# A change to a kernel

A Trainium2 kernel in raw Bass. Each change is traced through the code before it is run; then its result is given, and at the end why.

## The inputs

The reference program's inputs, by name, type and shape:

~~~text
x: float32 [32, 256, 64]
adj: float32 [256, 256]
L0_gnn_weight: float32 [320, 64]
L0_gnn_bias: float32 [64]
L1_gnn_Wh: float32 [8, 64, 128]
L1_gnn_bh: float32 [8, 128]
L1_gnn_W_out: float32 [1024, 64]
L1_gnn_b_out: float32 [64]
~~~

## The kernel

This version passes the check below. Parts that the changes do not touch are left out, as marked.

~~~python
import concourse.bass as bass
from concourse import mybir
from contextlib import ExitStack
P = 128
NEG_INF = 1e16
SLOPE = 0.01
EPS = 1e-5
MIX = "mix"
SLOTS = [0, 1, 2, 3, 4, 5, 6, 7, MIX]
LAG = dict(y=0, y_hi=0, read=-1, y_lo=0, scores=2, values=2, weighted=1, mask=1, masked=2, shifted=2,
           transposed=4, exp=3, applied=5, reciprocal=5, normalised=4, mix_bias=7, back=6, part_hi=6,
           part_lo=7, projected=8, biased=7, leaky=8, mix_leaky=9, residual=9, out=9)
def graph_block(nc, x, adj, l0_w, l0_b, wh, bh, w_out, b_out, out):
    F32 = mybir.dt.float32
    F32R = mybir.dt.float32r
    ALU = mybir.AluOpType
    ACT = mybir.ActivationFunctionType
    AX = mybir.AxisListType
    B, N, K = x.shape
    HEADS, _, D = wh.shape
    T = N // P
    NM = l0_w.shape[0] // K
    CB = 8
    CHUNKS = B // CB
    PAIRS = CB // 2
    BK = CB * K
    ctx = ExitStack()
    with ctx:
        def sb(name, shape, dt=F32):
            return ctx.enter_context(nc.sbuf_tensor(name, shape, dt))
        def sem(name):
            return ctx.enter_context(nc.semaphore(name))
        bank = [ctx.enter_context(nc.psum_tensor(f"bank{i}", [P, 512], F32)) for i in range(8)]
# ... lines 34 to 50 left out
        xs = sb("xs", [P, B, T, K])
        hn = sb("hn", [P, 3, T, CB, K])
        sq = sb("sq", [P, T, CB, K])
        ln_sum = sb("ln_sum", [P, 2, CB * T])
        ln_mean = sb("ln_mean", [P, 2, CB * T])
        ln_var = sb("ln_var", [P, 2, CB * T])
        ln_eps = sb("ln_eps", [P, 2, CB * T])
        ln_rs = sb("ln_rs", [P, 2, CB * T])
        minus_half = sb("minus_half", [P, CB * T])
        pair_t = sb("pair_t", [P, 2, PAIRS, N])
        conv_cd = sb("conv_cd", [P, 2, T, BK])
        conv_c, conv_d = conv_cd[:, 0, :, :], conv_cd[:, 1, :, :]
        scratch = sb("scratch", [P, 2 * T * CB * 2 * K])
        z_two = scratch[:, :].rearrange("p (c t b r k) -> p c t b r k", c=2, t=T, b=CB, r=2)
        z = sb("z", [P, B, T, K + 1])
        zt_hi = sb("zt_hi", [P, B, N], F32R)
        zt_lo = sb("zt_lo", [P, B, N], F32R)
        u = sb("u", [P, 3, T, N])
        msk = scratch[:, 6 * T * N:7 * T * N].rearrange("p (t n) -> p t n", t=T)
        nv = scratch[:, 0:3 * T * N].rearrange("p (i t n) -> p i t n", i=3, t=T)
        nmax = sb("nmax", [P, 3, T])
        pt = scratch[:, 3 * T * N:6 * T * N].rearrange("p (i t n) -> p i t n", i=3, t=T)
        rs = sb("rs", [P, 3, T])
        pz = sb("pz", [P, 2, T, 2, K])
        y = sb("y", [P, 2, N], F32R)
        pzt = sb("pzt", [P, 2, N], F32R)
        cat_raw = sb("cat_raw", [D, 2, 2, N])
        cat = sb("cat", [D, 2, N])
        m_ht = sb("m_ht", [P, N])
        m_hi = sb("m_hi", [P, N], F32R)
        m_lo = sb("m_lo", [P, N], F32R)
        m_stack = sb("m_stack", [P, N], F32R)
        m_hv = sb("m_hv", [P, T, K + 1])
        m_pz = sb("m_pz", [P, T, K])
        m_o = sb("m_o", [P, T, K])
        m_l = sb("m_l", [P, T, K])
        Y, HV, SC, ST, AV, CT, WO, ZT = bank
        XT = [bank[0], bank[1], bank[6], bank[7]]
        s_ld_x = [sem(f"x_loaded{c}") for c in range(CHUNKS)]
        s_ld_adj = sem("adj_loaded")
        s_ld_l0 = sem("conv_weights_loaded")
        s_ld_w = sem("weights_loaded")
        s_ident0 = sem("ident_zeroed")
        s_const = sem("constants_ready")
        s_w_mix = sem("conv_weights_steps")
        s_negadj = sem("neg_adj_ready")
        s_adj_tp = sem("adj_transposed")
        s_adj_t = sem("adj_t_in_sbuf")
        s_ln_sum = sem("layernorm_sum")
        s_ln_m = sem("layernorm_mean")
        s_ln_sub = sem("layernorm_centred")
        s_ln_sq = sem("layernorm_squares")
        s_ln_var = sem("layernorm_variance")
# ... lines 104 to 108 left out
        s_pt = sem("pairs_transposed")
        s_pt_sb = sem("pairs_in_sbuf")
        s_c0 = sem("conv_first_product")
        s_c1 = sem("conv_second_product")
        s_c2 = sem("conv_third_product")
        s_cc = sem("conv_first_in_sbuf")
        s_cd = sem("conv_second_in_sbuf")
        s_x1 = sem("x1_ready")
        s_two = sem("layernorm_doubled")
        s_xt = sem("graphs_transposed")
        s_xt_hi = sem("graphs_t_high")
        s_xt_lo = sem("graphs_t_low")
        s_wt = sem("head_weights_transposed")
        s_wt_sb = sem("head_weights_t_in_sbuf")
# ... lines 123 to 157 left out
        MIX_AT = SLOTS.index(MIX)
        class Slot:
            def __init__(self, r, at):
                self.kind, self.at = SLOTS[at], at
                self.is_mix = self.kind == MIX
                self.g = r - 1 if self.is_mix else r
                self.n = r * len(SLOTS) + at
                if type(r) is int and r == 0 and at < MIX_AT:
                    self.n = at + 1
                if type(r) is int and r == B:
                    self.n = r * len(SLOTS)
                self.r = r
                self.exists = type(self.g) is not int or 0 <= self.g < B
                self.mixes = self.g + 1
                if not self.is_mix:
                    self.heads = self.g * HEADS + (self.kind + 1)
                    self.pairs = self.g * (HEADS // 2) + (self.kind // 2 + 1)
                    self.half = self.kind // 2 % 2
                    self.odd = self.kind % 2
                    self.rows = slice(self.odd * K, (self.odd + 1) * K)
                    self.other_rows = slice((1 - self.odd) * K, (2 - self.odd) * K)
            def at_or_later(self, n):
                return type(self.g) is not int or self.n >= n
            def after(self, heads):
                return type(self.g) is not int or self.heads > heads
            def head_before(self, k):
                at = self.at
                while k:
                    at -= 1
                    if SLOTS[at] != MIX:
                        k -= 1
                return slot_at(self.r, at)
        def slot_at(b, at):
            while at < 0:
                at += len(SLOTS)
                b = b - 1
            while at >= len(SLOTS):
                at -= len(SLOTS)
                b = b + 1
            return Slot(b, at)
        def at_stage(b, p, stage):
            s = slot_at(b, p - LAG[stage])
            return s if s.exists else None
        def head_at(b, p, stage):
            s = at_stage(b, p, stage)
            return None if s is None or s.is_mix else s
        def mix_at(b, p, stage):
            s = at_stage(b, p, stage)
            return s if s is not None and s.is_mix else None
        def last_in_tile(b, p, stage):
            for back in (3, 6):
                s = slot_at(b, p - LAG[stage] - back)
                if s.exists:
                    return s
        def rounds(engine, body):
            body(0)
            body(1)
            with nc.Fori(2, B, engines=[engine]) as b:
                body(b)
            body(B)
            body(B + 1)
        def apart(eng):
            eng.sem_inc(s_apart, 1)
        def norm_number(which, c):
            order = [(1, 0), (1, 1), (1, 2)]
            for k in range(CHUNKS):
                order.append((2, k))
                if k + 3 < CHUNKS:
                    order.append((1, k + 3))
            return order.index((which, c))
        block = ctx.enter_context(nc.Block())
        @block.sync
        def _(sp):
            xv = x.rearrange("b (p t) k -> p b (t k)", t=T)
            xd = xs[:, :, :, :].rearrange("p b t k -> p b (t k)")
            for c in range(CHUNKS):
                sp.dma_start(xd[:, c * CB:(c + 1) * CB, :], xv[:, c * CB:(c + 1) * CB, :]).then_inc(s_ld_x[c], 16)
                if c == 0:
                    sp.dma_start(adj_raw[:, :, :], adj.rearrange("(p t) m -> p t m", t=T)).then_inc(s_ld_adj, 16)
            ov = out.rearrange("b (p t) k -> p b (t k)", t=T)
            def store(g):
                sp.wait_ge(m_y, g + 1)
                sp.dma_start(ov[:, bass.ds(g, 1), :], xd[:, bass.ds(g, 1), :]).then_inc(s_out, 16)
            with nc.Fori(0, B, engines=[mybir.EngineType.SP]) as g:
                store(g)
            sp.wait_ge(s_out, 16 * B)
        @block.gpsimd
        def _(pool):
# ... lines 246 to 251 left out
            pool.affine_select(out=ident[:, :], in_=ident[:, :], compare_op=ALU.not_equal, fill=1.0,
                               base=0, pattern=[[-1, P]], channel_multiplier=1).then_inc(s_const, 1)
            def squares(which, c):
                n = norm_number(which, c)
                pool.wait_ge(s_ln_sub, n + 1)
                if n >= 1:
                    pool.wait_ge(s_ln_var, n)
                here = hn[:, 2 if which == 2 else c % 2, :, :, :].rearrange("p t b k -> p (t b k)")
                pool.tensor_tensor(sq[:, :, :, :].rearrange("p t b k -> p (t b k)"), here, here, ALU.mult)\
                    .then_inc(s_ln_sq, 1)
            def power(which, c):
                pool.wait_ge(s_ln_eps, norm_number(which, c) + 1)
                pool.tensor_tensor(ln_rs[:, which - 1, :], ln_eps[:, which - 1, :], minus_half[:, :], ALU.pow)\
                    .then_inc(s_ln_rs, 1)
            def residual_bias(c):
                pool.wait_ge(s_ln_sub, norm_number(1, c) + 1)
                if c == 0:
                    pool.wait_ge(s_ld_l0, 3 * 16)
                here = xs[:, c * CB:(c + 1) * CB, :, :].rearrange("p b t k -> p (b t) k")
                pool.tensor_tensor(here, here, l0_bias[:, :].unsqueeze(1).broadcast_to([P, CB * T, K]),
                                   ALU.add).then_inc(s_xb, 1)
            pool.wait_ge(s_const, 5)
            for c in range(2):
                squares(1, c)
                power(1, c)
                residual_bias(c)
            squares(1, 2)
            for c in range(CHUNKS):
                if c + 2 < CHUNKS:
                    power(1, c + 2)
                    residual_bias(c + 2)
                squares(2, c)
                power(2, c)
                if c + 3 < CHUNKS:
                    squares(1, c + 3)
            def shift(b, p):
                s = at_stage(b, p, "shifted")
                if s is None:
                    return
                pool.wait_ge(a_nv, s.n)
                apart(pool)
                for t in range(T):
                    here = nv[:, s.at % 3, t, :]
                    last = pool.tensor_scalar(here, here, -1.0, nmax[:, s.at % 3, t:t + 1], ALU.mult, ALU.add)
                last.then_inc(a_dd, 1)
            def mix_bias(b, p):
                s = mix_at(b, p, "mix_bias")
                if s is not None:
                    pool.wait_ge(a_pz, s.n)
                    apart(pool)
                    pool.tensor_tensor(m_o[:, :, :], m_pz[:, :, :], out_b[:, :].unsqueeze(1).broadcast_to([P, T, K]),
                                       ALU.add).then_inc(m_bias, 1)
            def leaky(b, p):
                s = head_at(b, p, "leaky")
                if s is None:
                    return
                pool.wait_ge(h_cat, s.heads)
                if s.after(2):
                    pool.wait_ge(h_wo, s.heads - 2)
                apart(pool)
                pool.tensor_tensor(cat[:, s.odd, :], cat_raw[:, s.odd, 0, :], cat_raw[:, s.odd, 1, :],
                                   ALU.subtract).then_inc(h_lk, 1)
            def residual(b, p):
                s = mix_at(b, p, "residual")
                if s is not None:
                    pool.wait_ge(m_lk, s.mixes)
                    apart(pool)
                    here = xs[:, bass.ds(s.g, 1), :, :].rearrange("p b t k -> p (b t) k")
                    pool.tensor_tensor(here, m_l[:, :, :], here, ALU.add).then_inc(m_y, 1)
            def attend(b):
                for p in range(len(SLOTS)):
                    leaky(b, p)
                    mix_bias(b, p)
                    shift(b, p)
                    residual(b, p)
            rounds(mybir.EngineType.Pool, attend)
        @block.scalar
        def _(act):
            def pairs_to_sbuf(c):
                for i in range(2):
                    act.wait_ge(s_pt, 2 * c + i + 1)
                    if c >= 2 and i == 0:
                        act.wait_ge(s_c2, T * (c - 1))
                    act.activation(pair_t[:, c % 2, 2 * i:2 * i + 2, :].rearrange("p a n -> p (a n)"), bank[i][:, :],
                                   ACT.Copy).then_inc(s_pt_sb, 1)
            def first_to_sbuf(c):
                for t in range(T):
                    act.wait_ge(s_c0, T * c + t + 1)
                    if c >= 1 and t == 0:
                        act.wait_ge(s_c1, T * c)
                    act.activation(conv_c[:, t, :], bank[2 + t][:, :], ACT.Copy).then_inc(s_cc, 1)
            def second_to_sbuf(c):
                for t in range(T):
                    act.wait_ge(s_c1, T * c + t + 1)
                    if c >= 1 and t == 0:
                        act.wait_ge(s_c2, T * c)
                    act.activation(conv_d[:, t, :], bank[4 + t][:, :], ACT.Copy).then_inc(s_cd, 1)
            def doubled(c):
                act.wait_ge(s_z, T * (c + 1))
                if c >= 2:
                    act.wait_ge(s_xt, PAIRS * (c - 1))
                zc = z[:, c * CB:(c + 1) * CB, :, 0:K].rearrange("p b t k -> p t b k")
                for r in range(2):
                    act.activation(z_two[:, c % 2, :, :, r, :], zc, ACT.Copy).then_inc(s_two, 1)
            def graphs_high(c):
                for j in range(PAIRS):
                    i = c * PAIRS + j
                    act.wait_ge(s_xt, i + 1)
                    act.activation(zt_hi[:, 2 * i:2 * i + 2, :].rearrange("k b n -> k (b n)"), XT[j][:, :],
                                   ACT.Copy).then_inc(s_xt_hi, 1)
            lw = l0_w.rearrange("(m k) o -> k m o", k=K)
            for r in range(2):
                act.dma_start(l0_raw[r * K:(r + 1) * K, :, :], lw).then_inc(s_ld_l0, 16)
            act.dma_start(l0_bias[:, :], l0_b.partition_broadcast(P)).then_inc(s_ld_l0, 16)
            for r in range(2):
                act.dma_start(head_w[r * K:(r + 1) * K, :, :], wh.rearrange("h k d -> k h d")).then_inc(s_ld_w, 16)
            act.dma_start(head_b_rows[:, :], bh).then_inc(s_ld_w, 16)
            for r in range(2):
                act.dma_start(out_w[:, :, r, :], w_out.rearrange("(h d) o -> d h o", d=D)).then_inc(s_ld_w, 16)
            act.dma_start(out_b[:, :], b_out.partition_broadcast(P)).then_inc(s_ld_w, 16)
            act.wait_ge(s_const, 5)
            act.wait_ge(s_adj_tp, 1)
            act.activation(adj_t[:, :, :].rearrange("p t n -> p (t n)"), bank[0][:, :], ACT.Copy).then_inc(s_adj_t, 1)
            pairs_to_sbuf(0)
            first_to_sbuf(0)
            for c in range(CHUNKS):
                second_to_sbuf(c)
                if c + 1 < CHUNKS:
                    pairs_to_sbuf(c + 1)
                    first_to_sbuf(c + 1)
                if c >= 1:
                    doubled(c - 1)
                    graphs_high(c - 1)
            act.wait_ge(s_ld_w, 6 * 16)
            act.activation(head_hi[:, :, :], head_w[:, :, :], ACT.Copy).then_inc(s_w_hi, 1)
            act.wait_ge(s_wt, 1)
            for r in range(2):
                act.activation(head_wt[:, :, r, :], bank[4][:, :].rearrange("d (h k) -> d h k", h=HEADS),
                               ACT.Copy).then_inc(s_wt_sb, 1)
            act.activation(head_b[:, 0, :], bank[5][:, 0:HEADS], ACT.Copy)
            act.activation(head_b[:, 1, :], bank[5][:, 0:HEADS], ACT.Copy, scale=-SLOPE).then_inc(s_wt_sb, 1)
            act.wait_ge(s_gram, 1)
            act.activation(gram[:, :, :].rearrange("p h k -> p (h k)"), bank[2][:, :], ACT.Copy).then_inc(s_gram_hi, 1)
            doubled(CHUNKS - 1)
            graphs_high(CHUNKS - 1)
            def read(b, p):
                s = mix_at(b, p, "read")
                if s is not None:
                    act.wait_ge(h_wo, (s.g + 1) * HEADS)
                    act.activation(m_ht[:, :], WO[:, 0:N], ACT.Copy).then_inc(m_ht_sb, 1)
            def y_high(b, p):
                s = at_stage(b, p, "y_hi")
                if s is None:
                    return
                if s.is_mix:
                    act.wait_ge(m_ht_sb, s.mixes)
                    act.activation(m_hi[:, :], m_ht[:, :], ACT.Copy)
                    act.activation(m_stack[0:K, :], m_ht[0:K, :], ACT.Copy).then_inc(m_ht_hi, 1)
                    return
                act.wait_ge(p_y, s.pairs)
                if s.after(2):
                    act.wait_ge(a_sc, s.head_before(2).n)
                act.activation(y[s.rows, s.odd, :], Y[s.rows, 0:N], ACT.Copy).then_inc(h_y_hi, 1)
            def values(b, p):
                s = mix_at(b, p, "values")
                if s is not None:
                    act.wait_ge(m_tr, s.mixes)
                    act.activation(m_hv[:, :, 0:K], HV[:, 0:T * K].rearrange("p (t k) -> p t k", t=T),
                                   ACT.Copy).then_inc(m_hv_sb, 1)
            def exponentials(b, p):
                s = at_stage(b, p, "exp")
                if s is None:
                    return
                act.wait_ge(a_st, s.n)
                before = last_in_tile(b, p, "exp")
                if before is not None:
                    act.wait_ge(a_av, before.n)
                act.activation(pt[:, s.at % 3, :, :].rearrange("p t n -> p (t n)"), ST[:, :], ACT.Exp).then_inc(a_pt, 1)
            def normalise(b, p):
                s = at_stage(b, p, "normalised")
                if s is None:
                    return
                act.wait_ge(a_rs, s.n)
                if not s.is_mix and s.after(4):
                    act.wait_ge(p_zt, s.pairs - 2)
                for t in range(T):
                    here = m_pz[:, t, :] if s.is_mix else pz[:, s.half, t, s.odd, :]
                    last = act.activation(here, AV[:, t * (K + 1):t * (K + 1) + K], ACT.Copy,
                                          scale=rs[:, s.at % 3, t:t + 1])
                last.then_inc(a_pz, 1)
            def product_high(b, p):
                s = head_at(b, p, "part_hi")
                if s is None:
                    return
                act.wait_ge(p_zt, s.pairs)
                if s.after(2):
                    act.wait_ge(h_ct, s.heads - 2)
                act.activation(pzt[s.rows, s.odd, :], ZT[s.rows, 0:N], ACT.Copy).then_inc(h_pzt_hi, 1)
            def add_bias(b, p):
                s = head_at(b, p, "biased")
                if s is None:
                    return
                act.wait_ge(h_ct, s.heads)
                if s.after(2):
                    act.wait_ge(h_lk, s.heads - 2)
                source = CT[:, 0:N]
                act.activation(cat_raw[:, s.odd, 0, :], source, ACT.Relu, bias=head_b[:, 0, s.kind:s.kind + 1])
                act.activation(cat_raw[:, s.odd, 1, :], source, ACT.Relu, bias=head_b[:, 1, s.kind:s.kind + 1],
                               scale=-SLOPE).then_inc(h_cat, 1)
            def attend(b):
                for p in range(len(SLOTS)):
                    y_high(b, p)
                    product_high(b, p)
                    values(b, p)
                    read(b, p)
                    exponentials(b, p)
                    add_bias(b, p)
                    normalise(b, p)
            rounds(mybir.EngineType.Activation, attend)
        @block.vector
        def _(dve):
            def centre(which, c):
                n = norm_number(which, c)
                w = which - 1
                of = 2 if which == 2 else c % 2
                if which == 1:
                    dve.wait_ge(s_ld_x[c], 16)
                    if c >= 2:
                        dve.wait_ge(s_pt, 2 * (c - 1))
                src = xs[:, c * CB:(c + 1) * CB, :, :].rearrange("p b t k -> p t b k")
                dve.tensor_reduce(ln_sum[:, w, :].rearrange("p (t b) -> p t b", t=T), src, AX.X, ALU.add)\
                   .then_inc(s_ln_sum, 1)
                dve.wait_ge(s_ln_sum, n + 1)
                dve.tensor_scalar(ln_mean[:, w, :], ln_sum[:, w, :], 1.0 / K, None, ALU.mult).then_inc(s_ln_m, 1)
                dve.wait_ge(s_ln_m, n + 1)
                dve.tensor_tensor(hn[:, of, :, :, :], src,
                                  ln_mean[:, w, :].unsqueeze(2).broadcast_to([P, CB * T, K])
                                  .rearrange("p (t b) k -> p t b k", t=T), ALU.subtract).then_inc(s_ln_sub, 1)
            def variance(which, c):
                n = norm_number(which, c)
                w = which - 1
                dve.wait_ge(s_ln_sq, n + 1)
                dve.tensor_reduce(ln_var[:, w, :], sq[:, :, :, :].rearrange("p t b k -> p (t b) k"), AX.X, ALU.add)\
                   .then_inc(s_ln_var, 1)
                dve.wait_ge(s_ln_var, n + 1)
                dve.tensor_scalar(ln_eps[:, w, :], ln_var[:, w, :], 1.0 / K, EPS, ALU.mult, ALU.add).then_inc(s_ln_eps, 1)
            def first_norm(c):
                dve.wait_ge(s_ln_rs, norm_number(1, c) + 1)
                here = hn[:, c % 2, :, :, :].rearrange("p t b k -> p (t b) k")
                dve.scalar_tensor_tensor(here, here, 0.0, ln_rs[:, 0, :].unsqueeze(2).broadcast_to([P, CB * T, K]),
                                         ALU.max, ALU.mult).then_inc(s_hn, 1)
            def second_norm(c):
                dve.wait_ge(s_ln_rs, norm_number(2, c) + 1)
                for t in range(T):
                    dve.scalar_tensor_tensor(z[:, c * CB:(c + 1) * CB, t, 0:K], hn[:, 2, t, :, :], 0.0,
                                             ln_rs[:, 1, t * CB:(t + 1) * CB].unsqueeze(2).broadcast_to([P, CB, K]),
                                             ALU.max, ALU.mult).then_inc(s_z, 1)
            def residual_sum(c):
                dve.wait_ge(s_xb, c + 1)
                for t in range(T):
                    dve.wait_ge(s_c2, T * c + t + 1)
                    dve.tensor_tensor(xs[:, c * CB:(c + 1) * CB, t, :],
                                      bank[6 + t][:, :].rearrange("p (b k) -> p b k", b=CB),
                                      xs[:, c * CB:(c + 1) * CB, t, :], ALU.add).then_inc(s_x1, 1)
            def graphs_low(c, pairs):
                for j in pairs:
                    i = c * PAIRS + j
                    dve.wait_ge(s_xt_hi, i + 1)
                    dve.tensor_tensor(zt_lo[:, 2 * i:2 * i + 2, :].rearrange("k b n -> k (b n)"), XT[j][:, :],
                                      zt_hi[:, 2 * i:2 * i + 2, :].bitcast(F32).rearrange("k b n -> k (b n)"),
                                      ALU.subtract).then_inc(s_xt_lo, 1)
            centre(1, 0)
            variance(1, 0)
            dve.wait_ge(s_ld_l0, 3 * 16)
            dve.wait_ge(s_const, 5)
            dve.tensor_tensor(l0_sum[:, :], l0_raw[:, 2, :], l0_raw[:, 4, :], ALU.add).then_inc(s_w_mix, 1)
            dve.wait_ge(s_w_mix, 1)
            for r in range(2):
                q = slice(r * K, (r + 1) * K)
                dve.tensor_tensor(conv_w[q, 0, q], l0_raw[q, 0, :], l0_sum[q, :], ALU.subtract)
                dve.tensor_tensor(conv_w[q, 1, q], l0_raw[q, 1, :], l0_raw[q, 3, :], ALU.add)
                dve.tensor_scalar(conv_w[q, 2, q], l0_sum[q, :], 2.0, None, ALU.mult).then_inc(s_w_mix, 1)
            centre(1, 1)
            first_norm(0)
            variance(1, 1)
            dve.wait_ge(s_ld_adj, 16)
            for t in range(T):
                last = dve.tensor_scalar(neg_adj[:, t, :].rearrange("p (s q) -> p s q", s=T),
                                         adj_raw[:, t, :].rearrange("p (q s) -> p s q", s=T), -1.0, None, ALU.mult)
            last.then_inc(s_negadj, 1)
            first_norm(1)
            centre(1, 2)
            for c in range(CHUNKS):
                if c + 2 < CHUNKS:
                    variance(1, c + 2)
                residual_sum(c)
                dve.wait_ge(s_x1, T * (c + 1))
                centre(2, c)
                if c >= 1:
                    graphs_low(c - 1, range(PAIRS // 2))
                if c + 2 < CHUNKS:
                    first_norm(c + 2)
                if c >= 1:
                    graphs_low(c - 1, range(PAIRS // 2, PAIRS))
                variance(2, c)
                if c + 3 < CHUNKS:
                    centre(1, c + 3)
                second_norm(c)
            dve.wait_ge(s_gram_hi, 1)
            part = gram[K:P, :, :].rearrange("p h k -> p (h k)")
            dve.tensor_tensor(part, bank[2][K:P, :], part.bitcast(F32), ALU.subtract).then_inc(s_gram_lo, 1)
            dve.wait_ge(s_w_hi, 1)
            dve.tensor_tensor(head_lo[:, :, :], head_w[:, :, :], head_hi[:, :, :].bitcast(F32), ALU.subtract)\
               .then_inc(s_w_lo, 1)
            graphs_low(CHUNKS - 1, range(PAIRS))
            def weigh(b, p):
                s = at_stage(b, p, "weighted")
                if s is not None:
                    dve.wait_ge(a_sc, s.n)
                    dve.tensor_tensor(u[:, s.at % 3, :, :].rearrange("p t n -> p (t n)"), SC[:, :],
                                      neg_adj[:, :, :].rearrange("p t n -> p (t n)"), ALU.mult).then_inc(a_u, 1)
            def mask(b, p):
                s = at_stage(b, p, "mask")
                if s is not None:
                    dve.wait_ge(a_u, s.n)
                    if s.at_or_later(2):
                        dve.wait_ge(a_nv, s.n - 1)
                    dve.tensor_scalar(msk[:, :, :].rearrange("p t n -> p (t n)"),
                                      u[:, s.at % 3, :, :].rearrange("p t n -> p (t n)"), 0.0, NEG_INF,
                                      ALU.is_equal, ALU.mult).then_inc(a_msk, 1)
            def masked(b, p):
# ... lines 583 to 590 left out
                for t in range(T):
                    last = dve.tensor_tensor_reduce(nv[:, s.at % 3, t, :], msk[:, t, :], u[:, s.at % 3, t, :], 1.0, 3e38,
                                                    ALU.add, ALU.min, nmax[:, s.at % 3, t:t + 1])
                last.then_inc(a_nv, 1)
            def y_low(b, p):
                s = at_stage(b, p, "y_lo")
                if s is None:
                    return
                if s.is_mix:
                    dve.wait_ge(m_ht_hi, s.mixes)
                    dve.tensor_tensor(m_lo[:, :], m_ht[:, :], m_hi[:, :].bitcast(F32), ALU.subtract)
                    dve.tensor_tensor(m_stack[K:P, :], m_ht[K:P, :], m_hi[K:P, :].bitcast(F32), ALU.subtract)\
                       .then_inc(m_ht_lo, 1)
                    return
                dve.wait_ge(h_y_hi, s.heads)
                dve.tensor_tensor(y[s.other_rows, s.odd, :], Y[s.rows, 0:N], y[s.rows, s.odd, :].bitcast(F32),
                                  ALU.subtract).then_inc(h_y_lo, 1)
            def reciprocal(b, p):
                s = at_stage(b, p, "reciprocal")
                if s is None:
                    return
                dve.wait_ge(a_av, s.n)
                before = last_in_tile(b, p, "reciprocal")
                if before is not None:
                    dve.wait_ge(a_pz, before.n)
                dve.reciprocal(rs[:, s.at % 3, :], AV[:, K:T * (K + 1):K + 1]).then_inc(a_rs, 1)
            def mix_leaky(b, p):
                s = mix_at(b, p, "mix_leaky")
                if s is not None:
                    dve.wait_ge(m_bias, s.mixes)
                    dve.scalar_tensor_tensor(m_l[:, :, :], m_o[:, :, :], SLOPE, m_o[:, :, :],
                                             ALU.mult, ALU.max).then_inc(m_lk, 1)
            def product_low(b, p):
                s = head_at(b, p, "part_lo")
                if s is None:
                    return
                dve.wait_ge(h_pzt_hi, s.heads)
                dve.tensor_tensor(pzt[s.other_rows, s.odd, :], ZT[s.rows, 0:N],
                                  pzt[s.rows, s.odd, :].bitcast(F32), ALU.subtract).then_inc(h_pzt_lo, 1)
            def attend(b):
                for p in range(len(SLOTS)):
                    product_low(b, p)
                    reciprocal(b, p)
                    masked(b, p)
                    weigh(b, p)
                    y_low(b, p)
                    mix_leaky(b, p)
                    mask(b, p)
            rounds(mybir.EngineType.DVE, attend)
        @block.tensor
        def _(pe):
            pe.wait_ge(s_const, 5)
            pe.wait_ge(s_ld_adj, 16)
            for s in range(T):
                for t in range(T):
                    last = pe.transpose(bank[0][:, s * N + t * P:s * N + (t + 1) * P],
                                        adj_raw[:, t, s:N:T], ident[:, :])
            last.then_inc(s_adj_tp, 1)
            pe.wait_ge(s_adj_t, 1)
            def transpose_pairs(c):
                pe.wait_ge(s_hn, c + 1)
                for i in range(2):
                    if c >= 1:
                        pe.wait_ge(s_pt_sb, 2 * (c - 1) + i + 1)
                    if c >= 3:
                        pe.wait_ge(s_xt_lo, PAIRS * (c - 3) + i + 1)
                    for a in range(2):
                        for t in range(T):
                            g = 2 * (2 * i + a)
                            last = pe.transpose(bank[i][:, a * N + t * P:a * N + (t + 1) * P],
                                                hn[:, c % 2, t, g:g + 2, :].rearrange("p b k -> p (b k)"), ident[:, :])
                    last.then_inc(s_pt, 1)
            def weigh_pairs(c, t, out_bank, w, first):
                for a in range(PAIRS):
                    last = pe.matmul(out_bank[:, a * P:(a + 1) * P], pair_t[:, c % 2, a, t * P:(t + 1) * P],
                                     conv_w[:, w, :], start=(first and a == 0), stop=(a == PAIRS - 1),
                                     skip_group_check=True)
                return last
            def diffuse(out_bank, source, t):
                for m in range(T):
                    pe.matmul(out_bank[:, :], adj_t[:, m, t * P:(t + 1) * P], source[:, m, :],
                              start=(m == 0), stop=False, skip_group_check=True)
            def first_product(c):
                pe.wait_ge(s_pt_sb, 2 * (c + 1))
                if c == 0:
                    pe.wait_ge(s_w_mix, 3)
                for t in range(T):
                    if c >= 1:
                        pe.wait_ge(s_cc, T * (c - 1) + t + 1)
                    weigh_pairs(c, t, bank[2 + t], 2, True).then_inc(s_c0, 1)
            def second_product(c):
                pe.wait_ge(s_cc, T * (c + 1))
                for t in range(T):
                    if c >= 1:
                        pe.wait_ge(s_cd, T * (c - 1) + t + 1)
                    diffuse(bank[4 + t], conv_c, t)
                    weigh_pairs(c, t, bank[4 + t], 1, False).then_inc(s_c1, 1)
            def third_product(c):
                pe.wait_ge(s_cd, T * (c + 1))
                for t in range(T):
                    if c >= 1:
                        pe.wait_ge(s_x1, T * (c - 1) + t + 1)
                    if c >= 2:
                        pe.wait_ge(s_xt_lo, PAIRS * (c - 2) + 2 + t + 1)
                    diffuse(bank[6 + t], conv_d, t)
                    weigh_pairs(c, t, bank[6 + t], 0, False).then_inc(s_c2, 1)
            def transpose_graphs(c):
                pe.wait_ge(s_two, 2 * (c + 1))
                for j in range(PAIRS):
                    if j < 2:
                        pe.wait_ge(s_pt_sb, 2 * min(c + 2, CHUNKS - 1) + j + 1)
                    else:
                        pe.wait_ge(s_x1, T * min(c + 1, CHUNKS - 1) + j - 2 + 1)
                    if c >= 1:
                        pe.wait_ge(s_xt_lo, PAIRS * (c - 1) + j + 1)
                    for a in range(2):
                        for t in range(T):
                            last = pe.transpose(XT[j][:, a * N + t * P:a * N + (t + 1) * P],
                                                z_two[:, c % 2, t, 2 * j + a, :, :].rearrange("p r k -> p (r k)"),
                                                ident[:, :])
                    last.then_inc(s_xt, 1)
            transpose_pairs(0)
            first_product(0)
            for c in range(CHUNKS):
                second_product(c)
                if c + 1 < CHUNKS:
                    transpose_pairs(c + 1)
                    first_product(c + 1)
                third_product(c)
                if c >= 1:
                    transpose_graphs(c - 1)
            pe.wait_ge(s_ld_w, 6 * 16)
            for h in range(HEADS):
                pe.transpose(bank[4][:, h * K:(h + 1) * K], head_w[0:K, h, :], ident[0:K, 0:K])
            pe.transpose(bank[5][:, 0:HEADS], head_b_rows[:, :], ident[0:HEADS, 0:HEADS]).then_inc(s_wt, 1)
            pe.wait_ge(s_wt_sb, 3)
            for h in range(HEADS):
                two = head_wt[:, h, :, :].rearrange("d r k -> d (r k)")
                last = pe.matmul(bank[2][:, h * K:(h + 1) * K], two, head_wt[:, h, 0, :], start=True, stop=True)
            last.then_inc(s_gram, 1)
            transpose_graphs(CHUNKS - 1)
            pe.wait_ge(s_xt_lo, B // 2)
            pe.wait_ge(s_gram_lo, 1)
            pe.wait_ge(s_w_lo, 1)
            pe.wait_ge(s_negadj, 1)
            def weights_y(b, p):
                s = head_at(b, p, "y")
                if s is None or s.odd:
                    return
                if s.after(1):
                    pe.wait_ge(h_y_lo, s.heads - 1)
                two = gram[:, s.kind:s.kind + 2, :].rearrange("k h m -> k (h m)")
                for i, part in enumerate((zt_hi, zt_lo)):
                    last = pe.matmul(Y[:, 0:N], two, part[:, bass.ds(s.g, 1), :].rearrange("k b n -> k (b n)"),
                                     start=(i == 0), stop=(i == 1))
                last.then_inc(p_y, 1)
            def scores(b, p):
                s = at_stage(b, p, "scores")
                if s is None:
                    return
                pe.wait_ge(m_ht_lo if s.is_mix else h_y_lo, s.mixes if s.is_mix else s.heads)
                if s.at_or_later(2):
                    pe.wait_ge(a_u, s.n - 1)
                if s.is_mix:
                    apart(pe)
                    for t in range(T):
                        for i, part in enumerate((m_hi, m_lo)):
                            last = pe.matmul(SC[:, t * N:(t + 1) * N], m_stack[:, t * P:(t + 1) * P], part[:, :],
                                             start=(i == 0), stop=(i == 1))
                    last.then_inc(a_sc, 1)
                    for t in range(T):
                        last = pe.transpose(HV[:, t * K:(t + 1) * K], m_ht[0:K, t * P:(t + 1) * P], ident[0:K, 0:K])
                    last.then_inc(m_tr, 1)
                    return
                for t in range(T):
                    for i, part in enumerate((zt_hi, zt_lo)):
                        last = pe.matmul(SC[:, t * N:(t + 1) * N], y[:, s.odd, t * P:(t + 1) * P],
                                         part[:, bass.ds(s.g, 1), :].rearrange("k b n -> k (b n)"),
                                         start=(i == 0), stop=(i == 1))
                last.then_inc(a_sc, 1)
            def transpose(b, p):
                s = at_stage(b, p, "transposed")
                if s is None:
                    return
                pe.wait_ge(a_dd, s.n)
                if s.at_or_later(2):
                    pe.wait_ge(a_pt, s.n - 1)
                for col in range(T):
                    for t in range(T):
                        last = pe.transpose(ST[:, col * N + t * P:col * N + (t + 1) * P],
                                            nv[:, s.at % 3, t, col * P:(col + 1) * P], ident[:, :])
                last.then_inc(a_st, 1)
            def apply(b, p):
                s = at_stage(b, p, "applied")
                if s is None:
                    return
                pe.wait_ge(a_pt, s.n)
                if s.is_mix:
                    pe.wait_ge(m_hv_sb, s.mixes)
                if s.at_or_later(2):
                    pe.wait_ge(a_pz, s.n - 1)
                for t in range(T):
                    for m in range(T):
                        val = m_hv[:, m, :] if s.is_mix else z[:, bass.ds(s.g, 1), m, :].rearrange("p b k -> p (b k)")
                        last = pe.matmul(AV[:, t * (K + 1):(t + 1) * (K + 1)], pt[:, s.at % 3, m, t * P:(t + 1) * P],
                                         val, start=(m == 0), stop=(m == T - 1))
                last.then_inc(a_av, 1)
            def transpose_back(b, p):
                s = head_at(b, p, "back")
                if s is None or not s.odd:
                    return
                pe.wait_ge(a_pz, s.n)
                if s.after(2):
                    pe.wait_ge(h_pzt_lo, s.heads - 2)
                for t in range(T):
                    last = pe.transpose(ZT[:, t * P:(t + 1) * P],
                                        pz[:, s.half, t, :, :].rearrange("p h k -> p (h k)"), ident[:, :])
                last.then_inc(p_zt, 1)
            def project(b, p):
                s = head_at(b, p, "projected")
                if s is None:
                    return
                pe.wait_ge(h_pzt_lo, s.heads)
                if s.after(1):
                    pe.wait_ge(h_cat, s.heads - 1)
                for i, part in enumerate((head_hi, head_lo)):
                    last = pe.matmul(CT[:, 0:N], part[:, s.kind, :], pzt[:, s.odd, :],
                                     start=(i == 0), stop=(i == 1))
                last.then_inc(h_ct, 1)
            def project_out(b, p):
                s = head_at(b, p, "out")
                if s is None:
                    return
                pe.wait_ge(h_lk, s.heads)
                if s.kind == 0 and s.after(1):
                    pe.wait_ge(m_ht_sb, s.g)
                two = out_w[:, s.kind, :, :].rearrange("d r k -> d (r k)")
                pe.matmul(WO[:, 0:N], two, cat[:, s.odd, :], start=(s.kind == 0),
                          stop=(s.kind == HEADS - 1), skip_group_check=True).then_inc(h_wo, 1)
            def attend(b):
                for p in range(len(SLOTS)):
                    scores(b, p)
                    transpose(b, p)
                    project(b, p)
                    transpose_back(b, p)
                    apply(b, p)
                    project_out(b, p)
                    weights_y(b, p)
            rounds(mybir.EngineType.PE, attend)
_INS = ["x", "adj", "L0_gnn_weight", "L0_gnn_bias", "L1_gnn_Wh", "L1_gnn_bh", "L1_gnn_W_out", "L1_gnn_b_out"]
_OUTS = [((32, 256, 64), "float32")]
def kernel(**inputs):
    import numpy as _np
    import concourse.bacc as _bacc
    from concourse import mybir as _mybir
    from concourse.bass_utils import run_bass_kernel_spmd as _run
    nc = _bacc.Bacc("TRN2", target_bir_lowering=False, num_devices=1)
    arrays, args = {}, []
    for name in _INS:
        a = _np.ascontiguousarray(inputs[name])
        arrays[f"in_{name}_dram"] = a
        args.append(nc.dram_tensor(f"in_{name}_dram", a.shape, _mybir.dt.from_np(a.dtype), kind="ExternalInput").ap())
    for i, (shape, dtype) in enumerate(_OUTS):
        dt = _mybir.dt.from_np(_np.dtype(dtype))
        args.append(nc.dram_tensor(f"out_{i}_dram", shape, dt, kind="ExternalOutput").ap())
    graph_block(nc, *args)
    r = _run(nc, [arrays], core_ids=[0])
    got = tuple(r.results[0][f"out_{i}_dram"] for i in range(len(_OUTS)))
    return got[0]
~~~

## The check

Each version is built for the chip and then run in the instruction-level simulator with its race detector on. The run must end, and the outputs must be finite and agree with the reference within bounds. A version can fail by a data race, a semaphore race, a deadlock, NaN or inf, wrong values, a read of memory that it has not written, or a refusal by the build. The simulator fills memory that was never written with NaN and refuses most reads of bytes that still belong to an earlier tile.

## Change 1, to the kernel above

~~~diff
--- before.py
+++ after.py
@@ -62,6 +62,8 @@
         conv_c, conv_d = conv_cd[:, 0, :, :], conv_cd[:, 1, :, :]
         scratch = sb("scratch", [P, 2 * T * CB * 2 * K])
         z_two = scratch[:, :].rearrange("p (c t b r k) -> p c t b r k", c=2, t=T, b=CB, r=2)
+        z_last = conv_cd[:, :, :, :].rearrange("p a t (b k) -> p (a t b k)", k=K)\
+            .rearrange("p (t b r k) -> p t b r k", t=T, b=CB, r=2)
         z = sb("z", [P, B, T, K + 1])
         zt_hi = sb("zt_hi", [P, B, N], F32R)
         zt_lo = sb("zt_lo", [P, B, N], F32R)
@@ -86,6 +88,8 @@
         m_l = sb("m_l", [P, T, K])
         Y, HV, SC, ST, AV, CT, WO, ZT = bank
         XT = [bank[0], bank[1], bank[6], bank[7]]
+        def xt_bank(c, j):
+            return HV if c == CHUNKS - 1 else XT[j]
         s_ld_x = [sem(f"x_loaded{c}") for c in range(CHUNKS)]
         s_ld_adj = sem("adj_loaded")
         s_ld_l0 = sem("conv_weights_loaded")
@@ -216,6 +220,10 @@
                 body(b)
             body(B)
             body(B + 1)
+        LATE = dict(centre=1, squares=2, variance=3, power=4, norm=6, doubled=7, graphs=[9, 11, 13, 15])
+        LAST = CHUNKS - 1
+        def late_slot(b, p):
+            return b * len(SLOTS) + p if type(b) is int and b < 2 else None
         def apart(eng):
             eng.sem_inc(s_apart, 1)
         def norm_number(which, c):
@@ -280,10 +288,16 @@
                 if c + 2 < CHUNKS:
                     power(1, c + 2)
                     residual_bias(c + 2)
-                squares(2, c)
-                power(2, c)
+                if c != LAST:
+                    squares(2, c)
+                    power(2, c)
                 if c + 3 < CHUNKS:
                     squares(1, c + 3)
+            def late(b, p):
+                if late_slot(b, p) == LATE["squares"]:
+                    squares(2, LAST)
+                if late_slot(b, p) == LATE["power"]:
+                    power(2, LAST)
             def shift(b, p):
                 s = at_stage(b, p, "shifted")
                 if s is None:
@@ -324,6 +338,7 @@
                     mix_bias(b, p)
                     shift(b, p)
                     residual(b, p)
+                    late(b, p)
             rounds(mybir.EngineType.Pool, attend)
         @block.scalar
         def _(act):
@@ -352,12 +367,13 @@
                     act.wait_ge(s_xt, PAIRS * (c - 1))
                 zc = z[:, c * CB:(c + 1) * CB, :, 0:K].rearrange("p b t k -> p t b k")
                 for r in range(2):
-                    act.activation(z_two[:, c % 2, :, :, r, :], zc, ACT.Copy).then_inc(s_two, 1)
-            def graphs_high(c):
-                for j in range(PAIRS):
+                    to = z_last if c == LAST else z_two[:, c % 2]
+                    act.activation(to[:, :, :, r, :], zc, ACT.Copy).then_inc(s_two, 1)
+            def graphs_high(c, pairs):
+                for j in pairs:
                     i = c * PAIRS + j
                     act.wait_ge(s_xt, i + 1)
-                    act.activation(zt_hi[:, 2 * i:2 * i + 2, :].rearrange("k b n -> k (b n)"), XT[j][:, :],
+                    act.activation(zt_hi[:, 2 * i:2 * i + 2, :].rearrange("k b n -> k (b n)"), xt_bank(c, j)[:, :],
                                    ACT.Copy).then_inc(s_xt_hi, 1)
             lw = l0_w.rearrange("(m k) o -> k m o", k=K)
             for r in range(2):
@@ -381,7 +397,7 @@
                     first_to_sbuf(c + 1)
                 if c >= 1:
                     doubled(c - 1)
-                    graphs_high(c - 1)
+                    graphs_high(c - 1, range(PAIRS))
             act.wait_ge(s_ld_w, 6 * 16)
             act.activation(head_hi[:, :, :], head_w[:, :, :], ACT.Copy).then_inc(s_w_hi, 1)
             act.wait_ge(s_wt, 1)
@@ -392,8 +408,11 @@
             act.activation(head_b[:, 1, :], bank[5][:, 0:HEADS], ACT.Copy, scale=-SLOPE).then_inc(s_wt_sb, 1)
             act.wait_ge(s_gram, 1)
             act.activation(gram[:, :, :].rearrange("p h k -> p (h k)"), bank[2][:, :], ACT.Copy).then_inc(s_gram_hi, 1)
-            doubled(CHUNKS - 1)
-            graphs_high(CHUNKS - 1)
+            def late(b, p):
+                if late_slot(b, p) == LATE["doubled"]:
+                    doubled(LAST)
+                if late_slot(b, p) in LATE["graphs"]:
+                    graphs_high(LAST, [LATE["graphs"].index(late_slot(b, p))])
             def read(b, p):
                 s = mix_at(b, p, "read")
                 if s is not None:
@@ -467,6 +486,7 @@
                     exponentials(b, p)
                     add_bias(b, p)
                     normalise(b, p)
+                    late(b, p)
             rounds(mybir.EngineType.Activation, attend)
         @block.vector
         def _(dve):
@@ -517,7 +537,7 @@
                 for j in pairs:
                     i = c * PAIRS + j
                     dve.wait_ge(s_xt_hi, i + 1)
-                    dve.tensor_tensor(zt_lo[:, 2 * i:2 * i + 2, :].rearrange("k b n -> k (b n)"), XT[j][:, :],
+                    dve.tensor_tensor(zt_lo[:, 2 * i:2 * i + 2, :].rearrange("k b n -> k (b n)"), xt_bank(c, j)[:, :],
                                       zt_hi[:, 2 * i:2 * i + 2, :].bitcast(F32).rearrange("k b n -> k (b n)"),
                                       ALU.subtract).then_inc(s_xt_lo, 1)
             centre(1, 0)
@@ -545,25 +565,37 @@
                 if c + 2 < CHUNKS:
                     variance(1, c + 2)
                 residual_sum(c)
-                dve.wait_ge(s_x1, T * (c + 1))
-                centre(2, c)
+                if c != LAST:
+                    dve.wait_ge(s_x1, T * (c + 1))
+                    centre(2, c)
                 if c >= 1:
                     graphs_low(c - 1, range(PAIRS // 2))
                 if c + 2 < CHUNKS:
                     first_norm(c + 2)
                 if c >= 1:
                     graphs_low(c - 1, range(PAIRS // 2, PAIRS))
-                variance(2, c)
+                if c != LAST:
+                    variance(2, c)
                 if c + 3 < CHUNKS:
                     centre(1, c + 3)
-                second_norm(c)
+                if c != LAST:
+                    second_norm(c)
             dve.wait_ge(s_gram_hi, 1)
             part = gram[K:P, :, :].rearrange("p h k -> p (h k)")
             dve.tensor_tensor(part, bank[2][K:P, :], part.bitcast(F32), ALU.subtract).then_inc(s_gram_lo, 1)
             dve.wait_ge(s_w_hi, 1)
             dve.tensor_tensor(head_lo[:, :, :], head_w[:, :, :], head_hi[:, :, :].bitcast(F32), ALU.subtract)\
                .then_inc(s_w_lo, 1)
-            graphs_low(CHUNKS - 1, range(PAIRS))
+            def late(b, p):
+                if late_slot(b, p) == LATE["centre"]:
+                    dve.wait_ge(s_x1, T * CHUNKS)
+                    centre(2, LAST)
+                if late_slot(b, p) == LATE["variance"]:
+                    variance(2, LAST)
+                if late_slot(b, p) == LATE["norm"]:
+                    second_norm(LAST)
+                if late_slot(b, p) in LATE["graphs"]:
+                    graphs_low(LAST, [LATE["graphs"].index(late_slot(b, p))])
             def weigh(b, p):
                 s = at_stage(b, p, "weighted")
                 if s is not None:
@@ -636,6 +668,7 @@
                     y_low(b, p)
                     mix_leaky(b, p)
                     mask(b, p)
+                    late(b, p)
             rounds(mybir.EngineType.DVE, attend)
         @block.tensor
         def _(pe):
@@ -694,19 +727,23 @@
                         pe.wait_ge(s_xt_lo, PAIRS * (c - 2) + 2 + t + 1)
                     diffuse(bank[6 + t], conv_d, t)
                     weigh_pairs(c, t, bank[6 + t], 0, False).then_inc(s_c2, 1)
-            def transpose_graphs(c):
+            def transpose_graphs(c, pairs):
                 pe.wait_ge(s_two, 2 * (c + 1))
-                for j in range(PAIRS):
-                    if j < 2:
-                        pe.wait_ge(s_pt_sb, 2 * min(c + 2, CHUNKS - 1) + j + 1)
+                for j in pairs:
+                    if c == LAST:
+                        pe.wait_ge(s_xt_lo, PAIRS * c + j)
                     else:
-                        pe.wait_ge(s_x1, T * min(c + 1, CHUNKS - 1) + j - 2 + 1)
-                    if c >= 1:
-                        pe.wait_ge(s_xt_lo, PAIRS * (c - 1) + j + 1)
+                        if j < 2:
+                            pe.wait_ge(s_pt_sb, 2 * min(c + 2, CHUNKS - 1) + j + 1)
+                        else:
+                            pe.wait_ge(s_x1, T * min(c + 1, CHUNKS - 1) + j - 2 + 1)
+                        if c >= 1:
+                            pe.wait_ge(s_xt_lo, PAIRS * (c - 1) + j + 1)
+                    z2 = z_last if c == LAST else z_two[:, c % 2]
                     for a in range(2):
                         for t in range(T):
-                            last = pe.transpose(XT[j][:, a * N + t * P:a * N + (t + 1) * P],
-                                                z_two[:, c % 2, t, 2 * j + a, :, :].rearrange("p r k -> p (r k)"),
+                            last = pe.transpose(xt_bank(c, j)[:, a * N + t * P:a * N + (t + 1) * P],
+                                                z2[:, t, 2 * j + a, :, :].rearrange("p r k -> p (r k)"),
                                                 ident[:, :])
                     last.then_inc(s_xt, 1)
             transpose_pairs(0)
@@ -718,7 +755,7 @@
                     first_product(c + 1)
                 third_product(c)
                 if c >= 1:
-                    transpose_graphs(c - 1)
+                    transpose_graphs(c - 1, range(PAIRS))
             pe.wait_ge(s_ld_w, 6 * 16)
             for h in range(HEADS):
                 pe.transpose(bank[4][:, h * K:(h + 1) * K], head_w[0:K, h, :], ident[0:K, 0:K])
@@ -728,8 +765,11 @@
                 two = head_wt[:, h, :, :].rearrange("d r k -> d (r k)")
                 last = pe.matmul(bank[2][:, h * K:(h + 1) * K], two, head_wt[:, h, 0, :], start=True, stop=True)
             last.then_inc(s_gram, 1)
-            transpose_graphs(CHUNKS - 1)
-            pe.wait_ge(s_xt_lo, B // 2)
+            def late(b, p):
+                if late_slot(b, p) in LATE["graphs"]:
+                    transpose_graphs(LAST, [LATE["graphs"].index(late_slot(b, p))])
+            pe.wait_ge(s_xt_lo, PAIRS * LAST)
+            pe.wait_ge(s_x1, T * CHUNKS)
             pe.wait_ge(s_gram_lo, 1)
             pe.wait_ge(s_w_lo, 1)
             pe.wait_ge(s_negadj, 1)
@@ -836,6 +876,7 @@
                     apply(b, p)
                     project_out(b, p)
                     weights_y(b, p)
+                    late(b, p)
             rounds(mybir.EngineType.PE, attend)
 _INS = ["x", "adj", "L0_gnn_weight", "L0_gnn_bias", "L1_gnn_Wh", "L1_gnn_bh", "L1_gnn_W_out", "L1_gnn_b_out"]
 _OUTS = [((32, 256, 64), "float32")]
~~~

### Trace

**Step 1. Inventory, in diff order.**
- `z_last`: a view over all of `conv_cd`, shaped p t b r k.
- `xt_bank(c, j)`: `HV` (bank 1) for chunk 3, otherwise `XT[j]`.
- `LATE`, `LAST`, `late_slot`: chunk 3's second norm, doubling and graph transposes are tied to times b*9+p in rounds 0 and 1.
- Pool: `squares(2,3)` moves to time 2 and `power(2,3)` to time 4.
- ACT: `doubled(3)` moves to time 7, targeting `z_last`; `graphs_high(3,[j])` moves to times 9, 11, 13, 15. `late` is last in ACT's `attend`.
- DVE: `centre` at 1, `variance` at 3, `second_norm` at 6, `graphs_low(3,[j])` at 9, 11, 13, 15. `late` is last.
- PE: `transpose_graphs(3,[j])` at 9, 11, 13, 15. The waits before the rounds become `s_xt_lo >= 12` and `s_x1 >= 8`.

**Step 2. Sizes.** N=256 and K=64 come from `_OUTS`, so T=2, CB=8, CHUNKS=4, PAIRS=4, BK=512. `conv_cd` holds 2*2*512 = 2048 elements per partition and `z_last` needs 2*8*2*64 = 2048. They match, and nothing new is allocated.

**Step 3. Does `z_last` overwrite convolution data still being read?** `conv_c` is last read by `second_product(3)` and `conv_d` by `third_product(3)`, whose end gives `s_c2` = 8. `residual_sum(3)` waits for 8, and DVE only later issues `second_norm(3)`. `doubled(3)` opens with `act.wait_ge(s_z, T * (c + 1))`, that is 8, which only `second_norm(3)` completes. The chain s_c2, s_x1, s_z closes this.

**Step 4. Is `scratch` free when attention starts?** Its last `z_two` use is now chunk 2, read by PE transposes up to `s_xt` = 12. `graphs_low(2, ...)` in DVE's loop waits `s_xt_hi` up to 12, and ACT raises that only after `s_xt` = 12. DVE's `msk` and `nv` writes come after. ACT has itself passed `s_xt` = 12 before it writes `pt`. Ordered.

**Step 5. Are the banks free at round 0?**
- Banks 0 and 1 held chunk 2's pairs 0 and 1, covered by `s_xt_lo >= 12`.
- Banks 6 and 7 were read by `residual_sum(3)` and then by chunk 2's pairs 2 and 3, covered by `s_x1 >= 8` and the same 12.
- Bank 2 is covered by `s_gram_lo`, bank 3 by `s_cc` = 8 in `second_product(3)`, and banks 4 and 5 by `s_wt_sb` = 3.

Could `HV` collide with mix use? The first mix slot is (1,8). Its scores run at time 19, after `m_ht_lo`, which DVE raises at time 17, past the last late read at 15. No conflict in that order.

**Step 6. Late norm counts.** The order is (1,0),(1,1),(1,2),(2,0),(1,3),(2,1),(2,2),(2,3), so `norm_number(2,3)` = 7. At DVE time 1, `centre` raises `s_ln_sum`, `s_ln_m` and `s_ln_sub` to 8. Pool time 2 needs `a_nv` 1 for `shift`, then `s_ln_sub` 8 and `s_ln_var` 7, all available. DVE time 3 needs `s_ln_sq` 8, from Pool time 2. Pool time 4 needs `a_nv` 3, from DVE time 4, after `variance`; then `s_ln_eps` 8. DVE time 6 needs `s_ln_rs` 8, from Pool time 4. No cycle in this part.

**Step 7. Can ACT reach `doubled` at time 7?** ACT's `normalise` has lag 4, so at time 7 it handles slot (0,3), n=4, and waits `a_rs >= 4`. DVE's `reciprocal` has lag 5, so slot (0,3) is at DVE time 8. That needs `a_av` 4, from PE `apply` at PE time 8. DVE's `second_norm` at time 6 is already behind. Neither DVE nor PE waits up to time 8 on `s_two` 8, so `doubled(3)` is reached. The notable fact is that, where `normalise` has a slot at time t, ACT's end of time t requires DVE to have entered time t+1.

**Step 8. First graph pair, time 9 (b=1, p=0).** Does that one-time skew fit the new handshake?
- PE late: `pe.wait_ge(s_two, 2 * (c + 1))` = 8, met by ACT time 7; `s_xt_lo >= 12` is met. It raises `s_xt` to 13.
- DVE late(9): `graphs_low(LAST, [0])` does `dve.wait_ge(s_xt_hi, i + 1)` with i=12, so 13. Chunks 0 to 2 gave 12. The thirteenth comes only from ACT's `graphs_high(LAST, [0])`.
- ACT time 9 runs `normalise(b, p)` and then `late(b, p)`. `at_stage(1,0,"normalised")` is slot_at(1,-4) = (0,5), n=6, which exists. It executes `act.wait_ge(a_rs, s.n)`, needing 6.
- `a_rs` is incremented only in `reciprocal`. DVE time 5 handles slot (0,0), giving 1; DVE time 9 handles (0,4), giving 5. Slot (0,5) is handled at time 10, b=1, p=1, slot_at(1,-4).
- DVE time 10 comes after DVE late(9) in the same program.

The cycle is: ACT at `normalise` time 9 waits for `a_rs` 6, from DVE time 10; DVE waits in late(9) for `s_xt_hi` 13, from ACT late(9), which follows `normalise` time 9. The Trainium skill's big picture page says each engine has its own instruction stream and synchronises only through semaphores, so neither engine can pass its wait.

**Step 9. Could anything break the cycle?** `s_xt_hi` has one increment site, in `graphs_high`, and no call before ACT time 9 covers chunk 3. `late_slot(1,0)` is 9 for both engines, as b is a Python int there. The existing same-time ACT to DVE handshake, `h_y_hi`, avoids this because `y_high` stands before `normalise`. The new one stands after it. The left-out lines of `masked` belong to a function; they do not reorder `attend`.

**Step 10. Remaining pairs.** Times 11, 13 and 15 have the same shape (time 11 needs `a_rs` 8 from DVE time 12), but are never reached. Operands stay legal: ACT and DVE read PSUM and write SBUF, and PE writes PSUM.

**Step 11. Weighing.** Buffer reuse in `conv_cd`, `scratch` and bank 1 is ordered, and the norm chain advances. The cross wait at time 9 does not depend on timing, so it is met on every schedule. The forecast is that the run stops with ACT on `a_rs` >= 6 and DVE on `s_xt_hi` >= 13, and the other engines starve behind them.

Verdict before the run: it deadlocks (chance of passing: 2 in 100).

### Result

The version deadlocked.

~~~text
DeadlockException: Deadlock detected!
simulate(): machine quiescent with 7 timeline(s) still parked — deadlock:
  Core 0: ACT waits for DVE, DVE waits for ACT.
  The program has branches, so an instruction said to be still to come may never run.
  Core 0: ACT is stuck at I-617 (EventSemaphore, just before kernel.py:458): reciprocal (Sem150) is 5 and must be >= 6. DVE I-1344 (Reciprocal, kernel.py:648) would add 1, but comes 3 instructions after I-1339, where DVE is stuck; 21 more instructions would add to it.
  Core 0: DVE is stuck at I-1339 (TensorTensor, kernel.py:540): graphs_t_high (Sem133) is 12 and must be >= 13. ACT I-621 (Activation, kernel.py:376) would add 1, but comes 3 instructions after I-617, where ACT is stuck; 3 more instructions would add to it.
  Core 0: SP is stuck at I-2949 (FusedRegOps, just before kernel.py:248): mix_output_ready (Sem169) is 0 and must be >= 1. PL I-357 (TensorTensor, kernel.py:334) would add 1, but comes 101 instructions after I-183, where PL is stuck; 2 more instructions would add to it.
  Core 0: PE is stuck at I-2253 (EventSemaphore, just before kernel.py:857): head_normalised_t_low (Sem157) is 3 and must be >= 4. DVE I-1341 (TensorTensor, kernel.py:660) would add 1, but comes 1 instruction after I-1339, where DVE is stuck; 20 more instructions would add to it.
  Core 0: PL is stuck at I-183 (EventSemaphore, just before kernel.py:326): head_projected_with_bias (Sem159) is 3 and must be >= 4. ACT I-634 (Activation, kernel.py:478) would add 1, but comes 12 instructions after I-617, where ACT is stuck; 20 more instructions would add to it.
~~~

## Trying a fix

Step 8 found this cycle. ACT's stop at Sem150 `reciprocal`, 5 of 6, is `normalise` at time 9; DVE's stop at Sem133 `graphs_t_high`, 12 of 13, is `graphs_low(LAST, [0])`. ACT's `late` must therefore precede `normalise`, which also mends times 11, 13 and 15.

~~~diff
--- before.py
+++ after.py
@@ -486,6 +486,6 @@
                     exponentials(b, p)
                     add_bias(b, p)
+                    late(b, p)
                     normalise(b, p)
-                    late(b, p)
             rounds(mybir.EngineType.Activation, attend)
         @block.vector
~~~

ACT can now raise `s_xt_hi` before waiting on DVE's next time. At times 9, 11, 13 and 15 its earlier waits need PE no later than the next time's `transpose`, which needs no `late` of DVE at the same time. `doubled(LAST)` at 7 needs only DVE's `second_norm` at 6. The risk is a hidden race in the newly reached bank 1 handoffs, but the `s_xt_lo` counts 12 to 15 order them, so passing is likely. Chance of passing: 90 in 100.

The patched version passed the check.

The pass confirms that the swap cures the cycle and keeps the whole change; the patched version was not run on a chip. At times 7, 9, 11, 13 and 15, `normalise` now queues behind chunk 3's copies. "must therefore precede `normalise`" is too strong: later DVE times in `LATE` could also break the cycle. "needs only DVE's `second_norm`" omits `doubled`'s own wait for `s_xt` >= 8, already met. "need PE no later than the next time's `transpose`" falls short. At times 9, 11 and 13 `add_bias` has a slot and waits for `h_ct`, which PE raises in `project` of the next time, after that `transpose`. That `project` needs `h_pzt_lo` from DVE's `product_low` of the same time as `add_bias`, which stands before DVE's `late`, so at these times the swap still holds. Part of the waits in DVE's `masked` may be in the lines left out; for those only the passing run answers.

## Why change 1 failed

The rule comes from the code: where `normalise` has a slot at time t, as at 9, 11, 13 and 15, ACT cannot end time t before DVE's `reciprocal` of time t+1, so DVE's time-t `late` must not need an ACT instruction that follows `normalise` at time t. Before the change, all of chunk 3's graph copies stood ahead of the rounds, where no such wait exists.

A chip would hang too (not run): a skill page gives each engine its own instruction stream, joined only by semaphores, and the skill's page on debugging hangs calls unsatisfiable waits a cause of hangs.

The trace in hindsight. The forecast was right. Step 8 decided it, with both stuck waits and their exact values, and Step 7 supplied the skew between ACT and DVE. Step 9's remark on `h_y_hi` already pointed at the position that the patched version uses.

The recount agrees: `norm_number(2,3)` is 7, ACT at time 11 would need `a_rs` 8 from DVE time 12, and the first mix scores fall at time 19.

Step 9 speaks about left-out lines of `masked`; the first result shows DVE passing that function up to time 9. It did not settle the reuse of bank 1 for the later pairs or for the mix transposes, which the failing version never reached. The patched version reached them and passed the check.

To carry over. When work that passes between engines is moved into a software-pipelined loop, write out for each handshake the position of both calls within the step, and check that the producer's earlier waits need nothing, directly or through another engine, that the consumer does only after its own wait, be it later in the same step or in a later one.
